# A change to a kernel

A Trainium2 kernel in raw Bass. Each change is traced through the code before it is run; then its result is given, and at the end why.

## The reference

~~~python
import numpy as np
import jax
import jax.numpy as jnp
def _softmax(x, axis=-1):
    return jax.nn.softmax(x, axis=axis)
def _gelu(x):
    return jax.nn.gelu(x, approximate=True)
def _silu(x):
    return jax.nn.silu(x)
def _sigmoid(x):
    return jax.nn.sigmoid(x)
def _layernorm(x, axis=-1, eps=1e-05):
    m = jnp.mean(x, axis=axis, keepdims=True)
    v = jnp.var(x, axis=axis, keepdims=True)
    return (x - m) / jnp.sqrt(v + eps)
def _scatter_add(tgt, idx, src, axis=0):
    return tgt.at[idx].add(src)
def _segment_sum(src, seg, n):
    return jax.ops.segment_sum(src, seg, n)
kernel_name = 'mk_gnn_ffn_d1_gnn_r8_0d09bc'
def setup_inputs(seed: int=0):
    np.random.seed(seed)
    _w = jnp.asarray
    def _rec_inputs():
        import jax
        import jax.numpy as jnp
        _gk = jax.random.key(seed)
        x = -0.000125 + 0.9999 * jax.random.normal(jax.random.fold_in(_gk, 1), (8192, 512), jnp.float32)
        src = jax.random.randint(jax.random.fold_in(_gk, 2), (131072,), 0, 8192, jnp.int32)
        dst = jax.random.randint(jax.random.fold_in(_gk, 3), (131072,), 0, 8192, jnp.int32)
        _o = jnp.argsort(dst, stable=True)
        src = src[_o]
        dst = dst[_o]
        edge_weight = jax.random.uniform(jax.random.fold_in(_gk, 12), (131072,), jnp.float32, 0.0, 0.999998)
        return (x, src, dst, edge_weight)
    x, src, dst, edge_weight = _rec_inputs()
    def _L0_gnn_setup():
        import jax, jax.numpy as jnp
        import numpy as np
        N_NODES = 8192
        N_EDGES = 65536
        FEAT_DIM = 512
        EMBED_DIM = 512
        key = jax.random.key(seed)
        k1, k2, k3, k4, k5 = jax.random.split(key, 5)
        x = jax.random.normal(k1, (N_NODES, FEAT_DIM), dtype=jnp.float32)
        limit = float(np.sqrt(6.0 / (EMBED_DIM + FEAT_DIM)))
        weight = jax.random.uniform(k2, (EMBED_DIM, FEAT_DIM), dtype=jnp.float32, minval=-limit, maxval=limit)
        row = jax.random.randint(k3, (N_EDGES,), 0, N_NODES, dtype=jnp.int64)
        col = jax.random.randint(k4, (N_EDGES,), 0, N_NODES, dtype=jnp.int64)
        vals = jax.random.uniform(k5, (N_EDGES,), dtype=jnp.float32)
        return {'x': x, 'weight': weight, 'row': row, 'col': col, 'vals': vals}
    _L0_gnn_all = _L0_gnn_setup()
    _L0_gnn_in = {k: v for k, v in _L0_gnn_all.items() if k in ('weight',)}
    del _L0_gnn_all
    def _L0_ffn_setup():
        import jax, jax.numpy as jnp
        import numpy as np
        MARK_AX = 0
        OP_MUL = 1
        OPCODE_BASE = 2
        ALU_LO, ALU_HI = (64, 80)
        AX_CARRY_LO, AX_CARRY_HI = (96, 112)
        OUTPUT_LO, OUTPUT_HI = (128, 144)
        NIB_A, NIB_B, RESULT, OP_START = (0, 1, 2, 3)
        GE_DIM = 160
        N_POS = 8
        N_LAYERS = 7
        OPCODE = 27
        def _decode_nibble(x16):
            return jnp.argmax(x16 > 0.5, axis=-1).astype(x16.dtype)
        key = jax.random.key(seed)
        k1, k2, k3 = jax.random.split(key, 3)
        x_bd = jax.random.uniform(k1, (4, 1024, 512), dtype=jnp.float32)
        W = jax.random.normal(k2, (N_LAYERS, GE_DIM, GE_DIM), dtype=jnp.float32) * 0.05
        b = jax.random.normal(k3, (N_LAYERS, GE_DIM), dtype=jnp.float32) * 0.01
        return {'x_bd': x_bd, 'W': W, 'b': b}
    _L0_ffn_all = _L0_ffn_setup()
    _L0_ffn_in = {k: v for k, v in _L0_ffn_all.items() if k in ('W', 'b')}
    del _L0_ffn_all
    return {'x': x, 'src': src, 'dst': dst, 'edge_weight': edge_weight, 'L0_gnn_weight': _L0_gnn_in['weight'], 'L0_ffn_W': _L0_ffn_in['W'], 'L0_ffn_b': _L0_ffn_in['b']}
def reference(x, src, dst, edge_weight, L0_gnn_weight, L0_ffn_W, L0_ffn_b):
    import jax
    import jax.numpy as jnp
    def _L0_gnn_ref(x, weight, row, col, vals):
        import jax, jax.numpy as jnp
        import numpy as np
        N_NODES = 8192
        N_EDGES = 65536
        FEAT_DIM = 512
        EMBED_DIM = 512
        h = jnp.einsum('nf,ef->ne', x, weight)
        msgs = vals[:, None] * h[col]
        out = jax.ops.segment_sum(msgs, row, num_segments=N_NODES)
        return out
    def _L0_ffn_ref(x_bd, W, b):
        import jax, jax.numpy as jnp
        import numpy as np
        MARK_AX = 0
        OP_MUL = 1
        OPCODE_BASE = 2
        ALU_LO, ALU_HI = (64, 80)
        AX_CARRY_LO, AX_CARRY_HI = (96, 112)
        OUTPUT_LO, OUTPUT_HI = (128, 144)
        NIB_A, NIB_B, RESULT, OP_START = (0, 1, 2, 3)
        GE_DIM = 160
        N_POS = 8
        N_LAYERS = 7
        OPCODE = 27
        def _decode_nibble(x16):
            return jnp.argmax(x16 > 0.5, axis=-1).astype(x16.dtype)
        B, S, D = x_bd.shape
        mask = (x_bd[..., MARK_AX] >= 0.5) & (x_bd[..., OP_MUL] >= 0.5)
        a_lo = _decode_nibble(x_bd[..., ALU_LO:ALU_LO + 16])
        a_hi = _decode_nibble(x_bd[..., ALU_HI:ALU_HI + 16])
        b_lo = _decode_nibble(x_bd[..., AX_CARRY_LO:AX_CARRY_LO + 16])
        b_hi = _decode_nibble(x_bd[..., AX_CARRY_HI:AX_CARRY_HI + 16])
        op_val = x_bd[..., OPCODE_BASE + OPCODE]
        x_ge = jnp.zeros((B, S, N_POS, GE_DIM), dtype=x_bd.dtype)
        x_ge = x_ge.at[..., 0, NIB_A].set(a_lo)
        x_ge = x_ge.at[..., 1, NIB_A].set(a_hi)
        x_ge = x_ge.at[..., 0, NIB_B].set(b_lo)
        x_ge = x_ge.at[..., 1, NIB_B].set(b_hi)
        x_ge = x_ge.at[..., :, OP_START + OPCODE].set(op_val[..., None])
        h = x_ge
        for i in range(N_LAYERS):
            h = jnp.einsum('bspd,ed->bspe', h, W[i]) + b[i]
            if i < N_LAYERS - 1:
                h = jax.nn.relu(h)
        res_lo = jnp.clip(jnp.round(h[..., 0, RESULT]), 0, 15).astype(jnp.int32)
        res_hi = jnp.clip(jnp.round(h[..., 1, RESULT]), 0, 15).astype(jnp.int32)
        m = mask[..., None].astype(x_bd.dtype)
        add_lo = 2.0 * jax.nn.one_hot(res_lo, 16, dtype=x_bd.dtype) * m
        add_hi = 2.0 * jax.nn.one_hot(res_hi, 16, dtype=x_bd.dtype) * m
        out = x_bd.at[..., OUTPUT_LO:OUTPUT_LO + 16].add(add_lo)
        out = out.at[..., OUTPUT_HI:OUTPUT_HI + 16].add(add_hi)
        return out
    x = x + _L0_gnn_ref(_layernorm(x, axis=-1), L0_gnn_weight, src, dst, edge_weight)
    x = x + _L0_ffn_ref(_layernorm(x, axis=-1)[None], L0_ffn_W, L0_ffn_b)[0]
    return x
_drawn_inputs = setup_inputs
def setup_inputs(seed=0):
    import zlib
    import numpy as np
    out = dict(_drawn_inputs(seed))
    spreads = {}
    factors = {}
    for name, (base, spread) in spreads.items():
        noise = np.random.default_rng([zlib.crc32(name.encode()), seed]).standard_normal(out[name].shape)
        drawn = base * np.exp(spread * noise) if base else spread * noise
        out[name] = jnp.asarray(drawn.astype(out[name].dtype))
    for name, factor in factors.items():
        out[name] = (out[name] * factor).astype(out[name].dtype)
    return out
~~~

## The kernel

This version passes the check below. Parts that the changes do not touch are left out, as marked.

~~~python
from contextlib import ExitStack
from itertools import chain, islice
import concourse.bass as bass
from concourse import mybir
F32 = mybir.dt.float32
I32 = mybir.dt.int32
I16 = mybir.dt.int16
BF16 = mybir.dt.bfloat16
ALU = mybir.AluOpType
ACT = mybir.ActivationFunctionType
AX_X = mybir.AxisListType.X
def gnn_ffn(nc, x, src, dst, edge_weight, gnn_w, ffn_w, ffn_b, out):
    P = 128
    N, D = x.shape
    E = src.shape[0]
    T = N // P
    KD = D // P
    PARTS = 4
    NC = E // (P * PARTS)
    NS = NC + T - 1
    NSP = NC + T
    AHEAD = 8
    MORE = 2 * AHEAD
# ... lines 24 to 36 stand in the diff
    GH = G // 2
    GP = 96
    LH = L - 2
    NT = 4
# ... lines 41 to 46 left out
    GS = 216
# ... lines 48 to 54 left out
    def sort_slots():
# ... lines 56 to 76 left out
        for what in ("maxima", "counts", "rows"):
            yield what + " summed", 0, 0
            for _ in range(TURN_SLOTS):
                yield "rest", 0, 0
            yield what, 0, 0
    TURNS = 2 * (QB - 7) - 1
    SORT_SLOTS = list(sort_slots())
# ... lines 84 to 92 stand in the diff
        for g in range(2):
            for at, (what, _, _) in enumerate(SORT_SLOTS):
                if g and vector > end - 12.0 and not is_open:
                    head = at
# ... lines 97 to 106 left out
                vector += vector_times.get(what, 0.0)
                inverts.append(0)
                while b < LOADS and (vector > start + (b * LT + 1) * tile or what in ON_TENSOR and b <= n // LT):
                    inverts[-1], b = inverts[-1] + 1, b + 1
        inverts[-1] += LOADS - b
# ... lines 112 to 125 stand in the diff
        def sb(name, shape, dt=F32):
            return ctx.enter_context(nc.sbuf_tensor(name, shape, dt))
        def sem(name):
            return ctx.enter_context(nc.semaphore(name))
        h_dram = nc.dram_tensor("h_rows", [N, D], F32, kind="Internal").ap()
        x1 = sb("x1", [P, T, D])
        EARLY = 2 * LH * 2 * GP + 4 * GP + 4 * 2 * GS
        AT_S = RING * D
        AT_EARLY = AT_S + SR * P
# ... lines 135 to 141 stand in the diff
            at = [start]
            def carve(n, dt=F32):
                at[0] += n
                assert at[0] <= end, (at[0], end)
                v = region[:, at[0] - n:at[0]]
                return v if dt == F32 else v.bitcast(dt)
            return carve
        carve = carver(0, AT_IOTA)
        w_load = carve(KD * D).rearrange("p (k f) -> p k f", k=KD)
# ... lines 151 to 156 left out
        carve = carver(AT_EARLY, AT_IOTA)
        all_fwT = carve(2 * LH * 2 * GP)[0:GP, :]
        fwT = all_fwT.rearrange("p (h l e) -> p h l e", h=2, l=LH)
        all_fw_in = carve(4 * GP)[0:GP, :]
# ... lines 161 to 163 left out
        iota_n = region[:, AT_IOTA:AT_DATA].bitcast(I16)
        carve = carver(AT_DATA, AT_SORT)
        dst_i = [carve(NC, I32) for _ in range(PARTS)]
        src_f = [carve(NC) for _ in range(PARTS)]
# ... lines 168 to 177 stand in the diff
        chunk_end = carve(NC).bitcast(I32)
        tile_end = carve(T).bitcast(I32)
        carve = carver(0, AT_EARLY)
# ... lines 181 to 200 left out
        carve = carver(AT_IOTA, AT_DATA)
        wide = max(SLOTS + P, PASSES * GS)
        both = carve(wide)
# ... lines 204 to 214 left out
        ident = sb("ident", [P, P])
        before = sb("before", [P, P])
# ... lines 217 to 225 left out
        w_sum = sb("w_sum", [P, 2 * KD])
# ... lines 227 to 235 left out
        bias = sb("bias", [GP, 2, L - 1])
        fw_out = sb("fw_out", [GP, 2])
        b_out = sb("b_out", [1, 1])
        psum = ctx.enter_context(nc.psum_tensor("psum", [P, 8 * D], F32))
        banks = psum[:, 0:AGG * D].rearrange("p (t f) -> p t f", t=AGG)
        def bank(i, n=1):
            return psum[:, i * D:(i + n) * D]
        XT_BANK, LOW_BANK, KEY_BANK, WEIGHT_BANK = 4, 4, 6, 7
        turned_keys = bank(KEY_BANK)[:, 0:NC]
        turned_weights = bank(WEIGHT_BANK)[:, 0:NC]
        counted = bank(WEIGHT_BANK)[:, NC:NC + T + 1]
        s_w = sem("w_loaded")
        s_edge = [[sem(f"{what}_loaded{g}") for what in ("src", "dst", "weight")] for g in range(PARTS)]
        s_x = [sem(f"x_loaded{i}") for i in range(LOADS)]
        s_const = sem("constants")
        s_v = sem("vector_steps")
        s_sort = [sem(f"sort_steps{g}") for g in range(PARTS)]
        s_turn_k = [sem(f"keys_turned_psum{g}") for g in range(PARTS)]
        s_turn_w = [sem(f"weights_turned_psum{g}") for g in range(PARTS)]
        s_key_in = [sem(f"keys_turned{g}") for g in range(PARTS)]
        s_wgt_in = [sem(f"weights_turned{g}") for g in range(PARTS)]
# ... lines 257 to 260 left out
        s_sum, s_wmean, s_wc = sem("row_sums"), sem("w_means"), sem("w_centred")
        s_wtr, s_wev = sem("w_transposed"), sem("w_evacuated")
# ... lines 263 to 265 left out
        s_hst = [sem(f"h_stored{u}") for u in range(4)]
# ... lines 267 to 275 left out
        s_fz = sem("ffn_in_cleared")
# ... lines 277 to 300 left out
        def counters(eng, *names):
            found = [ctx.enter_context(eng.register(name)) for name in names]
# ... lines 303 to 308 left out
        def ranges(g, i):
            first, last = max(0, i - NC + 1), min(T - 1, i)
            return ({"min_val": g * T + 1 + first, "max_val": g * T + 1 + last},
                    {"min_val": g * NC + 1 + i - last, "max_val": g * NC + 1 + i - first})
        def not_below_zero(eng, loaded, wanted):
            for of, to in zip(loaded, wanted):
# ... lines 315 to 321 stand in the diff
                if what == "turn":
                    if turns == turn:
                        break
                    turns += 1
# ... lines 326 to 340 left out
        def _(sp):
            def load_edges(g):
                for to, given, done_by in zip((src_f[g].bitcast(I32), dst_i[g], weight[g]), (src, dst, edge_weight), s_edge[g]):
                    sp.dma_start(to, given.rearrange("(g p t) -> g p t", g=PARTS, p=P)[g]).then_inc(done_by, 16)
            def load_x(i):
# ... lines 346 to 375 stand in the diff
            def landed(c):
                sp.wait_ge(s_gat[c % RING], 16 * (c // RING + 1))
                sp.sem_inc(s_landed, 1)
            def free(c):
                g, i = divmod(c, NC)
                if i == 0:
                    sp.wait_ge(s_tab, g + 1)
                if i % MORE == 0:
                    sp.reg_load(ends, chunk_end[row_of(g), i:i + MORE])
# ... lines 385 to 396 stand in the diff
                for k in range(h * (QT // NH), (h + 1) * (QT // NH)):
                    t = slice(k * NH, (k + 1) * NH)
                    sp.wait_ge(s_hot, k + 1)
                    sp.dma_start(out_v[:, t, 0:late], x1[:, t, 0:late]).then_inc(s_out, 16)
            for h in range(QUARTERS):
                t = slice(h * QT, (h + 1) * QT)
                sp.wait_ge(s_y, (h + 1) * QT)
                sp.dma_start(out_v[:, t, late:D], x1[:, t, late:D]).then_inc(s_out, 16)
# ... lines 405 to 407 left out
            sp.wait_ge(s_out, 16 * (QUARTERS + T // NH))
        @block.gpsimd
        def _(pool):
# ... lines 411 to 425 stand in the diff
            for c in range(CH):
                g, i = divmod(c, NC)
                if c >= RING:
                    pool.wait_ge(s_free, c - RING + 1)
# ... lines 430 to 434 left out
                ).then_inc(s_gat[c % RING], 16)
            for h in range(QUARTERS):
# ... lines 437 to 439 left out
                for n in range(h * QT, (h + 1) * QT):
                    pool.tensor_scalar(x1[:, n, :], x1[:, n, :], gain[:, n:n + 1], shift[:, n:n + 1],
                                       ALU.mult, ALU.add).then_inc(s_y, 1)
        @block.scalar
        def _(act):
            act.preload_act_table(ACT.Sqrt)
            act.wait_ge(s_w, 16)
            sums = [0]
            def row_sum(a, func, bias, into):
                if sums[0] > 1:
                    act.wait_ge(s_sum, sums[0] - 1)
                act.activation(junk[:, sums[0] % 2, :], a, func, bias=bias, accum_out=into).then_inc(s_sum, 1)
                sums[0] += 1
            for k in range(KD):
                row_sum(w_load[:, k, :], ACT.Copy, 0.0, w_sum[:, k:k + 1])
# ... lines 455 to 461 stand in the diff
                act.wait_ge(s_x[n // LT], 16)
                row_sum(x1[:, n, :], ACT.Copy, 0.0, x_sum[:, n:n + 1])
            def x_means(b):
# ... lines 465 to 474 left out
            def w_out(k):
                act.wait_ge(s_wtr, k + 1)
                act.activation(wT[:, k, :], bank(k), ACT.Copy).then_inc(s_wev, 1)
            def xT_out(n):
                act.wait_ge(s_tr, n + 1)
                if n >= 2:
                    act.wait_ge(s_mm, n - 1)
                act.activation(xT[:, n % 2, :, :].rearrange("p k n -> p (k n)"), bank(XT_BANK + n % 2), ACT.Copy
                               ).then_inc(s_tev, 1)
            def h_rows_out(n):
                act.wait_ge(s_mm, n + 1)
                if n % LT == 0:
                    act.wait_ge(s_rstd, n // LT + 1)
                if n >= 4:
                    act.wait_ge(s_hst[n % 4], 16 * (n // 4))
                act.activation(h_out[:, n % 4, :], bank(n % 4), ACT.Copy, scale=x_rstd[:, n:n + 1]).then_inc(s_hev, 1)
            turned_out = [0, 0]
            def turn_out(g):
                turn = turned_out[g]
                turned_out[g] += 1
                buffer = progress(turn)[1]
# ... lines 496 to 502 stand in the diff
                        turn_out(g)
            def statistics():
                for b in range(LOADS):
                    for n in range(b * LT, (b + 1) * LT):
# ... lines 507 to 514 left out
                    yield
            known = statistics()
            def some_statistics(units):
# ... lines 518 to 536 stand in the diff
                act.activation(bank((u + 1) % AGG), x1[:, u % T, :], ACT.Copy).then_inc(s_seed, 1)
            ends = counters(act, *[f"tile_end{k}" for k in range(AHEAD)])
            ended = counters(act, "tile_ended")
# ... lines 540 to 542 left out
            for u in range(PARTS * T):
# ... lines 544 to 549 left out
                act.wait_ge(s_const, 7)
                act.wait_ge(s_done, ended[0])
                if g < PARTS - 1:
                    act.activation(x1[:, n, :], bank((u + 1) % AGG), ACT.Copy).then_inc(s_agg, 1)
                else:
                    act.activation(x1[:, n, :], bank((u + 1) % AGG), ACT.Copy, accum_out=all_sum[:, n:n + 1]).then_inc(s_agg, 1)
                if u + AGG < PARTS * T:
                    seed(u + AGG)
                if g == PARTS - 1:
# ... lines 559 to 561 left out
                    act.activation(neg_mean[:, :], all_sum[:, n:n + 1], ACT.Copy, scale=-1.0 / D).then_inc(s_ev, 1)
# ... lines 563 to 569 left out
            for l in range(LH):
                for h in range(2):
                    last = act.activation(fwT[0:GH, h, l, :].rearrange("p (s e) -> p s e", s=2)[:, :, 0:GH],
# ... lines 573 to 576 left out
            base = [ctx.enter_context(act.register(f"abase{i}")) for i in range(NT)]
            layers, single = counters(act, "layers_wanted", "act_alone")
# ... lines 579 to 587 left out
            def layers_of_pass(between):
                for l in range(L - 1):
                    act.reg_add(layers, layers, 1)
                    for e in range(2):
                        act.wait_ge(s_fs[e], layers)
                        act.activation(act_f[:, l % 2, e, :], bank(2 * (l % 2) + e)[0:GP, 0:2 * GS], ACT.Relu,
                                       bias=bias[:, e, l:l + 1]).then_inc(s_fa[e], 1)
# ... lines 595 to 613 left out
        def _(dve):
            steps = [0]
            def step(ins):
# ... lines 617 to 620 left out
            dve.wait_ge(s_const, 2)
            dve.tensor_copy(part_f[:, :], part_i[:, :])
            step(dve.tensor_scalar(odd_i[:, :], part_i[:, :], 1, None, ALU.bitwise_and))
            step(dve.tensor_scalar(odd_sign[:, 1:2], odd_i[:, :], 2.0, -1.0, ALU.mult, ALU.add))
# ... lines 625 to 633 stand in the diff
                    if what == "pack":
                        dve.wait_ge(s_edge[g][0], 16)
                        dve.tensor_scalar(keys[1].bitcast(I32), src_f[g].bitcast(I32), KEY, 0x3C000000,
                                          ALU.logical_shift_left, ALU.bitwise_or).then_inc(s_sort[g], 1)
                        dve.wait_ge(s_edge[g][1], 16)
                        dve.wait_ge(s_sort[g], 1)
                        dve.tensor_tensor(keys[0].bitcast(I32), keys[1].bitcast(I32), dst_i[g], ALU.bitwise_or
                                          ).then_inc(s_sort[g], 1)
                        dve.wait_ge(s_edge[g][2], 16)
                        done += 2
                    elif what == "flip":
                        a = keys[now]
                        dve.wait_ge(s_sort[g], done)
                        if k == 1:
                            v = a.rearrange("p (b q) -> p b q", q=4)[:, :, 2:4]
                            dve.tensor_scalar(v, v, -1.0, None, ALU.mult).then_inc(s_sort[g], 1)
                        elif k < 7:
                            u = 1 << (k - 1)
                            v = a.rearrange("p (b q) -> p b q", q=4 * u)[:, :, u:3 * u]
                            dve.tensor_scalar(v, v, -1.0, None, ALU.mult).then_inc(s_sort[g], 1)
                        elif k == 7:
                            v = a.rearrange("p (b s q) -> p b s q", s=2, q=64)
                            dve.tensor_scalar(v[:, :, 0, :], v[:, :, 0, :], odd_sign[:, 0:1], None, ALU.mult)
                            dve.tensor_scalar(v[:, :, 1, :], v[:, :, 1, :], odd_sign[:, 1:2], None, ALU.mult
                                              ).then_inc(s_sort[g], 1)
                        else:
                            u = 1 << (k - 8)
                            v = a.rearrange("p (b q) -> p b q", q=min(4 * u, NC))[:, :, u:min(3 * u, NC)]
                            dve.tensor_scalar(v, v, -1.0, None, ALU.mult).then_inc(s_sort[g], 1)
# ... lines 663 to 700 stand in the diff
                                          ).then_inc(s_index, 1)
                    elif what == "source":
                        src_i = keys[1 - now].bitcast(I32)
                        step(dve.tensor_scalar(src_i, keys[now].bitcast(I32), KEY, N - 1,
# ... lines 705 to 716 left out
                    elif what == "counts":
                        dve.wait_ge(s_const, 7)
# ... lines 719 to 727 left out
                    elif what == "rows":
                        dve.wait_ge(s_stair[g], 3)
                        r = row_of(g)
                        for cols, summed in ((slice(0, NC), turned_keys[r, :]), (slice(NC, NSP), counted[r, 0:T])):
                            dve.tensor_scalar(tile_of[r, cols], summed, float(g * T + 1), None, ALU.add)
                        dve.scalar_tensor_tensor(chunk_end[r, :], turned_weights[r, :], float(g * NS + 1),
                                                 iota_n[r, 0:NC], ALU.add, ALU.add).then_inc(s_tab, 1)
# ... lines 735 to 746 stand in the diff
            minus_tile, of_step = counters(dve, "dve_minus_tile", "dve_chunk")
            def build(g, i):
                if i % MORE == 0:
                    dve.reg_load(walk, tile_of[row_of(g), i:i + MORE])
                of_tile, of_chunk = ranges(g, i)
                dve.reg_alu(minus_tile, walk[i % MORE], -1, ALU.mult)
                dve.reg_alu(of_step, minus_tile, g * T + 1 + g * NC + 1 + i, ALU.add)
                tile = dve.snap(walk[i % MORE], **of_tile)
                chunk = dve.snap(of_step, **of_chunk)
                slot = g * NS + i
                if slot >= SR:
                    dve.wait_ge(s_done, slot + 1 - SR)
                dve.scalar_tensor_tensor(spread[:, slot % SR, :], iota_n[:, bass.ds((tile - (g * T + 1)) * P, P)],
                                         src_f[g][:, bass.ds(chunk - (g * NC + 1), 1)],
# ... lines 761 to 777 stand in the diff
                dve.memset(cleared, 0.0)
            dve.memset(zero_row[:, :], 0.0)
            dve.memset(upto[:, :], 0.0).then_inc(s_rese, 1)
# ... lines 781 to 783 left out
            def done(ins):
# ... lines 785 to 791 left out
            dve.tensor_scalar(gain[:, :], all_rstd[:, :], 1.0, None, ALU.add).then_inc(s_gain, 1)
# ... lines 793 to 851 left out
            def add_hots(h):
                for half in range(QT // NH):
                    k = h * (QT // NH) + half
                    t = slice(k * NH, (k + 1) * NH)
                    for g in range(NH // NT):
                        dve.wait_ge(s_sp, k * (NH // NT) + g + 1)
                        for i in range(NT):
                            n = k * NH + g * NT + i
                            last = dve.scalar_tensor_tensor(junk_b[:, i * P:(i + 1) * P], iota_p[:, :], place[:, n:n + 1],
# ... lines 861 to 876 left out
                    dve.tensor_tensor(x1[:, t, OUT0:OUT0 + 32], x1[:, t, OUT0:OUT0 + 32],
                                      hot.rearrange("p t s j -> p t (s j)"), ALU.add).then_inc(s_hot, 1)
# ... lines 879 to 891 left out
                    find_features(h + 2)
                answers(h)
# ... lines 894 to 905 stand in the diff
                if n >= 2:
                    pe.wait_ge(s_tev, n - 1)
                for k in range(KD):
                    last = pe.transpose(bank(XT_BANK + n % 2)[:, k * P:(k + 1) * P], x1[:, n, k * P:(k + 1) * P], ident[:, :])
                last.then_inc(s_tr, 1)
            def multiply(n):
                pe.wait_ge(s_tev, n + 1)
                if n < 4:
                    pe.wait_ge(s_wev, KD)
                else:
                    pe.wait_ge(s_hev, n - 3)
                for k in range(KD):
                    last = pe.matmul(bank(n % 4), xT[:, n % 2, k, :], wT[:, k, :], start=(k == 0), stop=(k == KD - 1))
                last.then_inc(s_mm, 1)
# ... lines 920 to 935 stand in the diff
                pe.wait_ge(s_sort[g], steps)
                for b in range(NC // P):
                    last = pe.transpose(bank(KEY_BANK)[:, b * P:(b + 1) * P], keys[buffer][:, b * P:(b + 1) * P], ident[:, :])
                last.then_inc(s_stair[g], 1)
            def sum_counts(g):
# ... lines 941 to 945 left out
                for b in range(blocks):
                    last = pe.matmul(counted[0:T, T:T + 1], below[:, b * T:(b + 1) * T], ones[:, 0:1],
                                     start=(b == 0), stop=(b == blocks - 1))
                last.then_inc(s_stair[g], 1)
            def sum_rows(g):
                buffer = progress(TURNS)[1]
# ... lines 952 to 956 left out
            turned = [0] * PARTS
            def of_sort(g, what):
                if what == "turn":
                    turn_edges(g, turned[g])
                    turned[g] += 1
                elif what == "maxima summed":
                    turn_maxima(g)
                elif what == "counts summed":
                    sum_counts(g)
# ... lines 966 to 973 stand in the diff
                    if tile == n:
                        of_sort(g, what)
# ... lines 976 to 978 left out
            def add_step(g, i):
                if i == 0:
                    pe.wait_ge(s_tab, g + 1)
                if i % MORE == 0:
                    pe.reg_load(walk, tile_of[row_of(g), i:i + MORE])
                tile = walk[i % MORE]
                pe.reg_alu(minus_tile, tile, -1, ALU.mult)
                pe.reg_alu(chunk, minus_tile, g * T + 1 + g * NC + 1 + i, ALU.add)
                pe.reg_alu(chunk_wanted, chunk, 0, ALU.max)
                pe.reg_alu(tile_wanted, tile, 0, ALU.max)
                slot = g * NS + i
                pe.wait_ge(s_op, slot + 1)
                pe.wait_ge(s_landed, chunk_wanted)
                pe.wait_ge(s_seed, tile_wanted)
                pe.matmul(banks[:, bass.ds(pe.snap(tile_wanted) % AGG, 1), :].rearrange("p t f -> p (t f)"),
# ... lines 994 to 1005 stand in the diff
            pe.wait_ge(s_fw, 32)
            for l in range(LH):
                for d in range(2):
                    for e in range(2):
                        o = l * D + d * G + e * GH
                        last = pe.transpose(psum[0:GH, o:o + GH], fw_load[:, e, l, d * GH:(d + 1) * GH],
                                            ident[0:GH, 0:GH])
            last.then_inc(s_fwt, 1)
            pe.wait_ge(s_win, 16 * 12)
            pe.wait_ge(s_fb, 16 * 5)
            base = [ctx.enter_context(pe.register(f"pbase{i}")) for i in range(NT)]
            layers, pass_no, single = counters(pe, "layers_done", "passes_done", "pe_alone")
            def rank_quarter(h):
# ... lines 1019 to 1023 left out
                pe.matmul(bank(7)[:, QT:2 * QT], ones[:, :], marked[:, t], start=True, stop=True).then_inc(s_rank2, 1)
            def pack_tiles(h, g):
# ... lines 1026 to 1029 left out
                for i in range(NT):
                    last = pe.matmul(bank(5 + 2 * (g % 2))[0:5, i * P:(i + 1) * P], f_in[:, k * NT + i, :],
                                     slot_hot[:, g * NT + i, :], start=True, stop=True)
                last.then_inc(s_pk, 1)
            def spread_tiles(h, g):
# ... lines 1035 to 1037 left out
                for i in range(NT):
                    b = pe.snap(base[i], min_val=0, max_val=SLOTS)
                    last = pe.matmul(bank(6)[:, i * P:(i + 1) * P], ones_b[:, :], answer[:, bass.ds(b, P)],
                                     start=True, stop=True)
                last.then_inc(s_sp, 1)
            def one_pass(slots, between):
                for l in range(L - 1):
                    if l:
                        pe.reg_add(layers, layers, 1)
                    for e in range(2):
                        to = bank(2 * (l % 2) + e)[0:GP, 0:2 * GS]
                        rows = slice(e * GP, (e + 1) * GP)
                        if l == 0:
                            for s in range(2):
                                last = pe.matmul(to[:, s * GS:(s + 1) * GS], fw_in[:, s, rows], packed[:, slots],
                                                 start=True, stop=True)
                        else:
                            for d in range(2):
                                if e == 0:
                                    pe.wait_ge(s_fa[d], layers)
                                last = pe.matmul(to, fwT[:, d, l - 1, rows], act_f[:, (l - 1) % 2, d, :],
# ... lines 1059 to 1113 left out
~~~

## The check

Each version is built for the chip and then run in the instruction-level simulator with its race detector on. The run must end, and the outputs must be finite and agree with the reference within bounds. A version can fail by a data race, a semaphore race, a deadlock, NaN or inf, wrong values, a read of memory that it has not written, or a refusal by the build. The simulator fills memory that was never written with NaN and refuses most reads of bytes that still belong to an earlier tile. The race detector takes semaphore waits and drains, with what follows from them, as order. Queue order serves between TensorE's matmuls and transposes, except in the row-tile case below; on another engine it does not order a compute instruction's write after an earlier compute instruction's read, whatever the distance. It also counts as data races, when nothing orders them, two engines on one PSUM bank and 32-partition quadrant, reads included; two matmuls from different row tiles of one tiling mode into one bank and quadrant; and two Pool instructions in which different Q7 cores both read or both write the same 16 partitions, the cores being counted from each operand's start partition. A wait on an engine's compute instruction covers its earlier compute instructions. Most reads of SBUF or PSUM bytes last written under another tensor's name are refused, padding included.

## Change 1, to the kernel above

~~~diff
--- before.py
+++ after.py
@@ -24,13 +24,14 @@
     CH = PARTS * NC
     KEY = 13
     QB = (NC * P).bit_length() - 1
-    RING = 8
+    RING = 10
     SR = 8
     AGG = 4
     BEHIND = 2
     TURN_SLOTS = 6
     FFN_AT = 16
     LOADS = 16
+    FIRST_LOADS = 6
     LT = T // LOADS
     LAST_STEPS = 12
     L, G = ffn_w.shape[0], ffn_w.shape[1]
@@ -84,9 +85,9 @@
     ON_TENSOR = ("turn", "maxima summed", "counts summed", "rows summed")
     assert sum(what == "turn" for what, _, _ in SORT_SLOTS) == TURNS
     def plan():
-        vector_times = {"pack": 6.0, "flip": 0.3, "keys": 0.6, "weights": 0.85, "turned": 1.9, "maxima": 2.5,
+        vector_times = {"pack": 6.0, "flip": 0.3, "keys": 0.65, "weights": 0.65, "turned": 1.9, "maxima": 2.5,
                         "counts": 2.0, "rows": 2.0, "index": 0.4, "source": 0.8}
-        turn, tile, start = 0.9, 3.75, 24.0
+        turn, tile, start = 0.9, 3.86, 15.5
         vector, tensor, n, behind, inverts, b = 3.0, start, 0, [], [], 0
         end = start + T * tile + turn * (TURNS + 3)
         head, is_open = 0, False
@@ -112,14 +113,18 @@
         return behind, inverts, head
     BEHIND_TILE, INVERTS, HEAD = plan()
     HEAD_TURNS = sum(what == "turn" for what, _, _ in SORT_SLOTS[:HEAD])
-    def slots_with_steps(g):
-        left = SORT_SLOTS[HEAD if g == 0 else 0:] if g + 1 < PARTS else []
-        share = {"keys": 1.0, "weights": 1.0, "turned": 1.2, "flip": 0.4, "rest": 0.5}
-        room = (NS - LAST_STEPS) / max(1.0, sum(share.get(what, 0.7) for what, _, _ in left))
-        found, at = [0] * NS, 0.0
-        for what, _, _ in left:
-            found[int(at * room)] += 1
-            at += share.get(what, 0.7)
+    def slots_with_steps():
+        left = [(g, slot) for g in range(1, PARTS) for slot in SORT_SLOTS[HEAD if g == 1 else 0:]]
+        def share(what):
+            return {"keys": 1.0, "weights": 0.9, "turned": 0.9, "flip": 0.4, "rest": 0.5}.get(what, 0.7)
+        shares = [share(what) for _, (what, _, _) in left]
+        room = ((PARTS - 1) * NS - LAST_STEPS) / sum(shares)
+        found, at = [0] * (PARTS * NS), 0.0
+        for (g, _), of_one in zip(left, shares):
+            step = int(at * room)
+            assert step < g * NS - LAST_STEPS
+            found[step] += 1
+            at += of_one
         return found
     ctx = ExitStack()
     with ctx:
@@ -135,7 +140,7 @@
         AT_IOTA = AT_EARLY + EARLY
         AT_DATA = AT_IOTA + N // 2
         AT_SORT = AT_DATA + PARTS * 3 * NC
-        AT_TAB = AT_SORT + 3 * NC + NC // 2
+        AT_TAB = AT_SORT + 4 * NC
         REGION = AT_TAB + NSP + NC + T
         region = sb("region", [P, REGION])
         def carver(start, end):
@@ -168,10 +173,10 @@
         weight = [carve(NC) for _ in range(PARTS)]
         carve = carver(AT_SORT, AT_TAB)
         keys = [carve(NC), carve(NC)]
-        rest = carve(NC + NC // 2)
+        rest = carve(2 * NC)
         swaps = [rest[:, i * NC // 2:(i + 1) * NC // 2].bitcast(I32) for i in range(2)]
-        low_kept = rest[:, NC:NC + NC // 2]
-        below = low_kept
+        other_weights = rest[:, NC:2 * NC]
+        below = other_weights[:, 0:NC // P * T]
         over = rest[0:T, 0:NSP]
         carve = carver(AT_TAB, REGION)
         tile_of = carve(NSP).bitcast(I32)
@@ -315,7 +320,10 @@
                 eng.reg_alu(to, of, 0, ALU.max)
         def row_of(g):
             return slice(32 * g, 32 * g + 1)
-        SORT_STEPS = {"pack": 2, "flip": 1, "keys": 3, "weights": 3}
+        SORT_STEPS = {"pack": 2, "flip": 1, "keys": 3, "weights": 2}
+        BY_SCALAR = (TURNS, HEAD_TURNS) + (0,) * (PARTS - 2)
+        def weights_of(g):
+            return weight[g], other_weights
         def progress(turn):
             steps = turns = buffer = 0
             for what, _, _ in SORT_SLOTS:
@@ -346,30 +354,37 @@
                 n = T // LOADS
                 sp.dma_start(x1[:, i * n:(i + 1) * n, :],
                              x[i * n * P:(i + 1) * n * P, :].rearrange("(t p) f -> p t f", p=P)).then_inc(s_x[i], 16)
+            sp.dma_start(w_load, gnn_w.rearrange("(k p) f -> p k f", p=P)).then_inc(s_w, 16)
             load_edges(0)
-            sp.dma_start(w_load, gnn_w.rearrange("(k p) f -> p k f", p=P)).then_inc(s_w, 16)
-            for i in range(LOADS):
+            for i in range(FIRST_LOADS):
                 load_x(i)
-            for g in range(1, PARTS):
-                load_edges(g)
             for n in range(T):
                 sp.wait_ge(s_hev, n + 1)
                 sp.dma_start(h_dram[n * P:(n + 1) * P, :], h_out[:, n % 4, :]).then_inc(s_hst[n % 4], 16)
+                batch, left = divmod(n, LT)
+                if left == 0 and FIRST_LOADS + batch < LOADS:
+                    load_x(FIRST_LOADS + batch)
+                elif left == 0 and 0 < FIRST_LOADS + batch - LOADS + 1 < PARTS:
+                    load_edges(FIRST_LOADS + batch - LOADS + 1)
             def load_ffn():
                 sp.wait_ge(s_fz, 4)
                 for h in range(2):
                     sp.dma_start(fw_load[:, h, :, :], ffn_w[1:L - 1, h * GH:(h + 1) * GH, :].rearrange("l e d -> e l d")
                                  ).then_inc(s_fw, 16)
+                    yield
                 with nc.allow_non_contiguous_dma(reason="columns of the first layer, and the biases: a few hundred words"):
                     for r, s, c in ((0, 0, IN_A), (2, 0, IN_B), (4, 0, IN_OP), (1, 1, IN_A), (3, 1, IN_B), (4, 1, IN_OP)):
                         for h in range(2):
                             sp.dma_start(fw_in[r:r + 1, s, h * GP:h * GP + GH], ffn_w[0:1, h * GH:(h + 1) * GH, c]
                                          ).then_inc(s_win, 16)
+                            yield
                     for h in range(2):
                         e = slice(h * GH, (h + 1) * GH)
                         sp.dma_start(bias[0:GH, h, :], ffn_b[0:L - 1, e].rearrange("l e -> e l")).then_inc(s_fb, 16)
+                        yield
                         sp.dma_start(fw_out[0:GH, h:h + 1], ffn_w[L - 1, RESULT:RESULT + 1, e].rearrange("a e -> e a")
                                      ).then_inc(s_fb, 16)
+                        yield
                     sp.dma_start(b_out[:, :], ffn_b[L - 1:L, RESULT:RESULT + 1]).then_inc(s_fb, 16)
             ends = counters(sp, *[f"chunk_end{k}" for k in range(MORE)])
             ended = counters(sp, "chunk_ended")
@@ -385,12 +400,13 @@
                 not_below_zero(sp, ends[i % MORE:i % MORE + 1], ended)
                 sp.wait_ge(s_done, ended[0])
                 sp.sem_inc(s_free, 1)
+            ffn = load_ffn()
             for c in range(CH):
                 landed(c)
                 if c >= BEHIND:
                     free(c - BEHIND)
-                if c == FFN_AT:
-                    load_ffn()
+                if c >= FFN_AT and c % 2 == 0:
+                    next(ffn, None)
             out_v = out.rearrange("(t p) f -> p t f", p=P)
             late = OUT0 + 32
             def store_hots(h):
@@ -411,15 +427,15 @@
             pool.iota(iota_p[:, :], [[1, P]], base=0, channel_multiplier=0,
                       allow_small_or_imprecise_dtypes=True).then_inc(s_const, 1)
             pool.iota(part_i[:, :], [[0, 1]], base=0, channel_multiplier=1).then_inc(s_const, 1)
+            pool.iota(iota_n, [[1, N]], base=0, channel_multiplier=0,
+                      allow_small_or_imprecise_dtypes=True).then_inc(s_const, 1)
             pool.memset(ones[:, :], 1.0).then_inc(s_const, 1)
-            pool.wait_ge(s_const, 3)
+            pool.wait_ge(s_const, 4)
             pool.affine_select(out=ident[:, :], in_=ones[:, :], compare_op=ALU.is_equal, fill=0.0, base=0,
                                pattern=[[1, P]], channel_multiplier=-1).then_inc(s_const, 1)
             pool.affine_select(out=before[:, :], in_=ones[:, :], compare_op=ALU.is_gt, fill=0.0, base=0,
                                pattern=[[1, P]], channel_multiplier=-1).then_inc(s_const, 1)
             pool.iota(rev[:, :], [[0, 4], [-1, 16]], base=16, channel_multiplier=0,
-                      allow_small_or_imprecise_dtypes=True).then_inc(s_const, 1)
-            pool.iota(iota_n, [[1, N]], base=0, channel_multiplier=0,
                       allow_small_or_imprecise_dtypes=True).then_inc(s_const, 1)
             for u in range(4):
                 pool.wait_ge(s_hst[u], 16 * (T // 4))
@@ -455,7 +471,7 @@
             act.wait_ge(s_sum, sums[0])
             act.activation(w_sum[:, KD:2 * KD], w_sum[:, 0:KD], ACT.Copy, scale=-1.0 / D).then_inc(s_wmean, 1)
             act.wait_ge(s_wmean, 1)
-            for k in range(KD):
+            for k in range(KD // 2):
                 act.activation(w_load[:, k, :], w_load[:, k, :], ACT.Identity, bias=w_sum[:, KD + k:KD + k + 1]
                                ).then_inc(s_wc, 1)
             def x_sums(n):
@@ -496,7 +512,7 @@
                 act.wait_ge(s_turn_k[g], turn + 1)
                 act.activation(keys[buffer], turned_keys, ACT.Copy).then_inc(s_key_in[g], 1)
                 act.wait_ge(s_turn_w[g], turn + 1)
-                act.activation(weight[g], turned_weights, ACT.Copy).then_inc(s_wgt_in[g], 1)
+                act.activation(weights_of(g)[buffer], turned_weights, ACT.Copy).then_inc(s_wgt_in[g], 1)
             def turns_out(n):
                 for tile, g, what in BEHIND_TILE:
                     if tile == n and what == "turn":
@@ -518,19 +534,25 @@
                 for _ in range(units):
                     next(known, None)
             act.wait_ge(s_v, 1)
+            xT_out(0)
             for k in range(KD):
                 w_out(k)
+            xT_out(1)
             some_statistics(LT)
-            xT_out(0)
+            xT_out(2)
             some_statistics(LT + 2)
+            xT_out(3)
             for n in range(T):
-                if n:
+                if n > 3:
                     xT_out(n)
-                    h_rows_out(n - 1)
-                    turns_out(n - 1)
-                some_statistics(3)
-            h_rows_out(T - 1)
-            turns_out(T - 1)
+                if n > 1:
+                    h_rows_out(n - 2)
+                    turns_out(n - 2)
+                if n > 2:
+                    some_statistics(4 if n == 3 else 3)
+            for n in range(T - 2, T):
+                h_rows_out(n)
+                turns_out(n)
             def seed(u):
                 if u >= AGG:
                     act.wait_ge(s_agg, u - AGG + 1)
@@ -625,9 +647,12 @@
             step(dve.tensor_scalar(odd_sign[:, 0:1], odd_sign[:, 1:2], -1.0, None, ALU.mult))
             def sort_edges(g):
                 done = turns = now = half = 0
+                weights = weights_of(g)
+                keys_now, weights_now = keys[0], weights[0]
+                def both(a, j):
+                    return a.rearrange("p (b s d) -> p b s d", s=2, d=1 << (j if j < 7 else j - 7))
                 def pairs(a, j):
-                    v = a.rearrange("p (b s d) -> p b s d", s=2, d=1 << (j if j < 7 else j - 7))
-                    return v[:, :, 0, :], v[:, :, 1, :]
+                    return both(a, j)[:, :, 0, :], both(a, j)[:, :, 1, :]
                 def single(a, j):
                     return a.rearrange("p (b d) -> p b d", d=1 << (j if j < 7 else j - 7))
                 for what, k, j in SORT_SLOTS:
@@ -663,38 +688,40 @@
                         done += 1
                         dve.wait_ge(s_sort[g], done)
                     elif what == "keys":
-                        low, high = pairs(keys[now], j)
+                        low, high = pairs(keys_now, j)
                         to_low, to_high = pairs(keys[1 - now], j)
-                        low_w, high_w = pairs(weight[g], j)
                         swap = single(swaps[half], j)
-                        kept = single(low_kept, j)
                         dve.wait_ge(s_sort[g], done - 1)
                         dve.tensor_tensor(swap, low, high, ALU.is_gt).then_inc(s_sort[g], 1)
-                        if turns:
+                        if turns > BY_SCALAR[g]:
+                            dve.wait_ge(s_turn_w[g], turns)
+                        elif turns:
                             dve.wait_ge(s_wgt_in[g], turns)
                         dve.wait_ge(s_sort[g], done)
-                        dve.tensor_copy(kept, low_w).then_inc(s_sort[g], 1)
+                        dve.tensor_copy(weights[1 - now], weights_now).then_inc(s_sort[g], 1)
                         dve.wait_ge(s_sort[g], done + 1)
                         dve.tensor_tensor(to_low, low, high, ALU.min).then_inc(s_sort[g], 1)
                         done += 3
                     elif what == "weights":
                         dve.wait_ge(s_sort[g], done - 1)
-                        dve.copy_predicated(low_w, swap, high_w).then_inc(s_sort[g], 1)
+                        dve.tensor_tensor(to_high, low, high, ALU.max).then_inc(s_sort[g], 1)
                         dve.wait_ge(s_sort[g], done)
-                        dve.tensor_tensor(to_high, low, high, ALU.max).then_inc(s_sort[g], 1)
-                        dve.wait_ge(s_sort[g], done + 1)
-                        dve.copy_predicated(high_w, swap, kept).then_inc(s_sort[g], 1)
-                        done += 3
+                        dve.copy_predicated(both(weights[1 - now], j),
+                                            swap.unsqueeze(2).to_broadcast(both(weights_now, j).shape),
+                                            both(weights_now, j)[:, :, ::-1, :]).then_inc(s_sort[g], 1)
+                        done += 2
                         now = 1 - now
                         half = 1 - half
+                        keys_now, weights_now = keys[now], weights[now]
                     elif what == "turned":
                         turns += 1
-                        if turns > (TURNS, HEAD_TURNS, 0, 0)[g]:
+                        if turns <= BY_SCALAR[g]:
+                            dve.wait_ge(s_key_in[g], turns)
+                        else:
+                            weights_now = turned_weights
                             dve.wait_ge(s_turn_k[g], turns)
-                            dve.tensor_copy(keys[now], turned_keys).then_inc(s_key_in[g], 1)
-                            dve.wait_ge(s_turn_w[g], turns)
-                            dve.tensor_copy(weight[g], turned_weights).then_inc(s_wgt_in[g], 1)
-                        dve.wait_ge(s_key_in[g], turns)
+                            dve.tensor_copy(keys_now, turned_keys).then_inc(s_key_in[g], 1)
+                            dve.wait_ge(s_key_in[g], turns)
                     elif what == "index":
                         dve.wait_ge(s_sort[g], done)
                         dve.tensor_scalar(dst_i[g], keys[now].bitcast(I32), N - 1, None, ALU.bitwise_and
@@ -735,12 +762,19 @@
                         dve.wait_ge(s_tab, g + 1)
                     yield what
             inverted = [0]
+            centred = [False]
             def invert(b):
                 dve.wait_ge(s_sd, b + 1)
                 dve.reciprocal(x_rstd[:, b * LT:(b + 1) * LT], x_sd[:, b * LT:(b + 1) * LT]).then_inc(s_rstd, 1)
                 inverted[0] += 1
             second = sort_edges(1)
             for what, ready in zip(chain(sort_edges(0), islice(second, HEAD)), INVERTS):
+                if not centred[0]:
+                    dve.wait_ge(s_wmean, 1)
+                    for k in range(KD // 2, KD):
+                        dve.tensor_scalar(w_load[:, k, :], w_load[:, k, :], w_sum[:, KD + k:KD + k + 1], None, ALU.add
+                                          ).then_inc(s_wc, 1)
+                    centred[0] = True
                 for _ in range(ready):
                     invert(inverted[0])
             walk = counters(dve, *[f"dve_tile{k}" for k in range(MORE)])
@@ -761,17 +795,16 @@
                                          weight[g][:, bass.ds(chunk - (g * NC + 1), 1)].to_broadcast([P, P]),
                                          ALU.is_equal, ALU.mult).then_inc(s_op, 1)
             dve.wait_ge(s_mm, T)
-            for g in range(PARTS):
-                following = second if g == 0 else sort_edges(g + 1)
-                for i, slots in enumerate(slots_with_steps(g)):
-                    build(g, i)
-                    for _ in range(slots):
-                        next(following)
-                    if g == 0 and i == SR:
-                        for u in range(4):
-                            dve.wait_ge(s_hst[u], 16 * (T // 4))
-                        for cleared in (all_fwT, all_fw_in, bias.rearrange("p h l -> p (h l)"), fw_out[:, :]):
-                            dve.memset(cleared, 0.0).then_inc(s_fz, 1)
+            for u in range(4):
+                dve.wait_ge(s_hst[u], 16 * (T // 4))
+            following = chain(second, *[sort_edges(g) for g in range(2, PARTS)])
+            for at, slots in enumerate(slots_with_steps()):
+                build(*divmod(at, NS))
+                for _ in range(slots):
+                    next(following)
+                if at == SR:
+                    for cleared in (all_fwT, all_fw_in, bias.rearrange("p h l -> p (h l)"), fw_out[:, :]):
+                        dve.memset(cleared, 0.0).then_inc(s_fz, 1)
             go, = counters(dve, "dve_live")
             dve.wait_ge(s_ev, 2 * T)
             for cleared in (packed, answer):
@@ -894,12 +927,13 @@
             add_hots(QUARTERS - 1)
         @block.tensor
         def _(pe):
-            pe.wait_ge(s_const, 4)
-            pe.wait_ge(s_wc, KD)
-            for k in range(KD):
-                for j in range(KD):
-                    last = pe.transpose(bank(k)[:, j * P:(j + 1) * P], w_load[:, j, k * P:(k + 1) * P], ident[:, :])
-                last.then_inc(s_wtr, 1)
+            pe.wait_ge(s_const, 5)
+            def turn_w():
+                pe.wait_ge(s_wc, KD)
+                for k in range(KD):
+                    for j in range(KD):
+                        last = pe.transpose(bank(k)[:, j * P:(j + 1) * P], w_load[:, j, k * P:(k + 1) * P], ident[:, :])
+                    last.then_inc(s_wtr, 1)
             def turn_x(n):
                 if n % LT == 0:
                     pe.wait_ge(s_x[n // LT], 16)
@@ -920,16 +954,17 @@
             def turn_edges(g, turn):
                 steps, buffer = progress(turn)
                 pe.wait_ge(s_sort[g], steps - 1)
-                if turn or g:
-                    pe.wait_ge(s_key_in[g if turn else g - 1], turn if turn else TURNS)
+                if 0 < turn <= BY_SCALAR[g]:
+                    pe.wait_ge(s_key_in[g], turn)
                 for b in range(NC // P):
                     last = pe.transpose(bank(KEY_BANK)[:, b * P:(b + 1) * P], keys[buffer][:, b * P:(b + 1) * P], ident[:, :])
                 last.then_inc(s_turn_k[g], 1)
                 pe.wait_ge(s_sort[g], steps)
-                if turn or g:
-                    pe.wait_ge(s_wgt_in[g if turn else g - 1], turn if turn else TURNS)
+                if 0 < turn <= BY_SCALAR[g]:
+                    pe.wait_ge(s_wgt_in[g], turn)
                 for b in range(NC // P):
-                    last = pe.transpose(bank(WEIGHT_BANK)[:, b * P:(b + 1) * P], weight[g][:, b * P:(b + 1) * P], ident[:, :])
+                    last = pe.transpose(bank(WEIGHT_BANK)[:, b * P:(b + 1) * P],
+                                        weights_of(g)[buffer][:, b * P:(b + 1) * P], ident[:, :])
                 last.then_inc(s_turn_w[g], 1)
             def turn_maxima(g):
                 steps, buffer = progress(TURNS)
@@ -966,8 +1001,10 @@
                 elif what == "rows summed":
                     sum_rows(g)
             turn_x(0)
+            turn_x(1)
+            turn_w()
             for n in range(T):
-                if n + 1 < T:
+                if 0 < n < T - 1:
                     turn_x(n + 1)
                 multiply(n)
                 for tile, g, what in BEHIND_TILE:
@@ -994,12 +1031,12 @@
                           spread[:, slot % SR, :],
                           gathered[:, bass.ds(pe.snap(chunk_wanted) % RING, 1), :].rearrange("p s f -> p (s f)"),
                           start=False, stop=True, skip_group_check=True).then_inc(s_done, 1)
-            for g in range(PARTS):
-                following = islice(SORT_SLOTS, HEAD if g == 0 else 0, None)
-                for i, slots in enumerate(slots_with_steps(g)):
-                    add_step(g, i)
-                    for what, _, _ in islice(following, slots):
-                        of_sort(g + 1, what)
+            following = chain.from_iterable(((g, what) for what, _, _ in SORT_SLOTS[HEAD if g == 1 else 0:])
+                                            for g in range(1, PARTS))
+            for at, slots in enumerate(slots_with_steps()):
+                add_step(*divmod(at, NS))
+                for of_part, what in islice(following, slots):
+                    of_sort(of_part, what)
             assert turned == [TURNS] * PARTS
             go, = counters(pe, "pe_live")
             pe.wait_ge(s_x1, 1)
~~~

### Trace

1. The diff, in order.
- RING 8→10, FIRST_LOADS=6.
- plan() timings change; slots_with_steps becomes one list over parts 1–3.
- AT_TAB grows by NC/2; `low_kept` becomes `other_weights`, and `below` is a slice of it.
- SORT_STEPS "weights" 3→2; BY_SCALAR and weights_of are new.
- SP: w first, six x loads, then x and edge loads paced by s_hev; load_ffn is a generator.
- Pool: iota_n moves to third place on s_const.
- ACT: half of the centring goes to DVE; turn_out writes `weights_of(g)[buffer]`; xT_out and h_rows_out are reordered.
- DVE: weights ping-pong, may be read from PSUM bank 7; s_hst waits move before the builds.
- PE: s_const 5, turn_w later, bank-reuse waits keyed on BY_SCALAR, one slot chain.

2. Does s_const still name the right writers? Order is iota_p 1, part_i 2, iota_n 3, ones 4, ident 5, before 6, rev 7. Pool waits 4 before reading `ones`. PE's wait of 5 covers ident, DVE's 2 covers part_i, and waits of 7 cover all. Closed.

3. Space. NC=256, T=64, LH=5: EARLY=1920+384+1728=4032 words. AT_S=5120, AT_EARLY=6144, AT_IOTA=10176, AT_DATA=14272, AT_SORT=17344, AT_TAB=18368, REGION=19008 words = 76032 B. x1 is 131072 B; ident and before add 1024: 208128 B. Against about 208 KiB usable, as the Trainium skill's SBUF page puts it, about 4,700 B remain for small tensors, some in left-out lines. Growth is 4608 B. Of these, iota_p and ones are 512 B each. The total cannot be closed, but looks feasible.

4. `pe.snap(chunk_wanted) % RING` now divides by 10 instead of 8. The values stay in 0..9 of a ten-slot buffer. Whether a non-power-of-two remainder lowers is not shown. Other uses of RING are Python arithmetic. Ring progress: gather c needs s_free c-9, given by free(c-10) in SP's trip c-8, which needs landed(c-8), an earlier gather. No cycle.

5. `spread` moves from word 4096 to 5120, onto other early buffers (lines 151–156 left out). Who still uses them? The waits `dve.wait_ge(s_hst[u], 16 * (T // 4))` now stand before the first build. Those DMAs followed s_hev 64, so ACT's earlier instructions and the matmuls it waited on are covered. Closed by that loop.

6. Weight centring. ACT handles k=0,1, DVE k=2,3, both after s_wmean; ACT's row sums precede s_wmean. PE waits s_wc for KD=4, met only by all four increments. DVE does it after the pack slot, which waits only on the part-0 edge loads. Closed.

7. One compare stage, with done=d. is_gt after d-1 (previous max complete) reads keys_now and writes the other half of swaps. Wait d covers the previous copy_predicated; then `dve.tensor_copy(weights[1 - now], weights_now)` rewrites the buffer it read. Wait d+1; min writes keys[1-now], whose last readers finished by d. done=d+3. Wait d+2: copy finished; max. Wait d+3; copy_predicated, whose mask and target are ready. done=d+5, and SORT_STEPS gives 3+2. Values: target is a copy, and where swap holds it takes the partner through `[:, :, ::-1, :]`, mask broadcast over s. Shapes are (p, b, 2, d) throughout. Right.

8. Does the final weight land in weight[g]? QB=15, so 15·16/2=120 stages: even, now=0. The builds read weight[g]. Before turn 0 there are 28 stages, even too. `below` overlays other_weights only after "index" waits on done, and DVE's rows wait `s_stair[g], 3` precedes the next sort. Closed.

9. PSUM on vector turns: weights_now = turned_weights. The copy is preceded by `dve.wait_ge(s_turn_w[g], turns)`; copy_predicated follows. PE next writes bank 7 after `pe.wait_ge(s_sort[g], steps)`, which includes that copy_predicated; it writes bank 6 after steps-1, later than the waited key copy. For scalar turns, turn index t from 1 to BY_SCALAR waits key_in and wgt_in ≥ t, which covers ACT's reads of the turn before. For turn 0 of part g the removed waits are replaced: s_sort[g] follows DVE's rows reads of the previous part, and DVE itself waited ACT's last wgt_in in the stages after it. One data input from PSUM, mask in SBUF. No bank race.

10. ACT order at the start: xT_out(0), w_out 0–3, xT_out(1), statistics, xT_out(2) (s_tr 3, s_mm 1), xT_out(3) (s_tr 4, s_mm 2). PE: turn_x 0, 1, turn_w, multiply 0, turn_x 2, multiply 1, turn_x 3. All satisfiable. n=63: xT_out(63) needs turn_x(63) in trip 62; it exists. Multiply(n) needs h_rows_out(n-4), long done.

11. turns_out is one tile later: turns_out(m) now follows xT_out(m+2), hence PE's ops at tile m. Two dependent turns at one tile would hang. Does plan() permit it? The first turn falls near 3+6+28·1.3≈46 µs, tile 8, so the prologue is clear. Between turns DVE spends at least 1.9+1.3 µs, so a plan that moves to a later tile until tensor time passes vector time separates them; that placement is in lines 97–106, left out. Turns at adjacent tiles are safe: turns_out(m) needs only turn_x(m+2), issued before tile m+1's ops.

12. Paced loads. Load 6 follows s_hev 1; statistics reach batch 6 around n=19. Load 15 follows h_rows_out(36), ACT n=38; statistics need it near n=48. Edges 1–3 come at n=40, 44, 48; pack of part 1 comes near 226 µs, about tile 50, after enough inverts. Units: 4+6+4+180=194 against about 160. Closed.

13. slots_with_steps: NS=319, 945 positions. `assert step < g * NS - LAST_STEPS` needs part 1's remaining share at about 96% or less of a full sort; HEAD supplies that, its exact value depending on left-out lines. DVE and PE consume the same lists; the table is written before the last yield, so build(g, 0) finds it.

14. load_ffn has 16 yields and a tail, 17 calls, all met on even c from 16. It waits s_fz first; DVE gives that at step 8, independent of SP beyond c=16.

15. No printed line gives a fault. The riskiest new access is DVE reading bank 7 directly across a stage, closed by `pe.wait_ge(s_sort[g], steps)`. Left open are the remainder by 10, the space margin, turn placement and the assertion. The forecast is a pass.

Verdict before the run: it passes the check (chance of passing: 71 in 100).

### Result

The version gave wrong values.

~~~text
output 0 (8192, 512): relative error 4.565e-01 (under 2e-2 is asked for); farthest at (6093, 81): -0.43210476636886597 for 33.9732551574707
~~~

## Trying a fix

The message gives a relative error of 4.565e-01 against 2e-2 and, at (6093, 81), -0.432 beside 33.97: finite values, no race. Step 8 counts 120 compare stages. `TURNS = 2 * (QB - 7) - 1` is 15, while k=8..15 with two turns each would make 16. So likely (the slot list is left out) the last merge stops after j=14..7, leaving order within a chunk free: 105+8=113 stages, odd. The change's weight ping-pong then ends in `other_weights`, whereas `build` reads `weight[g]`, one stage stale. A swap there leaves about half of the edges with another edge's weight. Repair must end in `weight[g]`. The first turn passes through PSUM, so the two buffers can change roles there without a copy; turns 1 to 14 and ACT's evacuation must follow.

~~~diff
--- before.py
+++ after.py
@@ -323,6 +323,6 @@
         SORT_STEPS = {"pack": 2, "flip": 1, "keys": 3, "weights": 2}
         BY_SCALAR = (TURNS, HEAD_TURNS) + (0,) * (PARTS - 2)
-        def weights_of(g):
-            return weight[g], other_weights
+        def weights_of(g, turns):
+            return (other_weights, weight[g]) if turns else (weight[g], other_weights)
         def progress(turn):
             steps = turns = buffer = 0
@@ -513,5 +513,5 @@
                 act.activation(keys[buffer], turned_keys, ACT.Copy).then_inc(s_key_in[g], 1)
                 act.wait_ge(s_turn_w[g], turn + 1)
-                act.activation(weights_of(g)[buffer], turned_weights, ACT.Copy).then_inc(s_wgt_in[g], 1)
+                act.activation(weights_of(g, turn + 1)[buffer], turned_weights, ACT.Copy).then_inc(s_wgt_in[g], 1)
             def turns_out(n):
                 for tile, g, what in BEHIND_TILE:
@@ -648,5 +648,5 @@
             def sort_edges(g):
                 done = turns = now = half = 0
-                weights = weights_of(g)
+                weights = weights_of(g, 0)
                 keys_now, weights_now = keys[0], weights[0]
                 def both(a, j):
@@ -716,4 +716,6 @@
                     elif what == "turned":
                         turns += 1
+                        weights = weights_of(g, turns)
+                        weights_now = weights[now]
                         if turns <= BY_SCALAR[g]:
                             dve.wait_ge(s_key_in[g], turns)
@@ -965,5 +967,5 @@
                 for b in range(NC // P):
                     last = pe.transpose(bank(WEIGHT_BANK)[:, b * P:(b + 1) * P],
-                                        weights_of(g)[buffer][:, b * P:(b + 1) * P], ident[:, :])
+                                        weights_of(g, turn)[buffer][:, b * P:(b + 1) * P], ident[:, :])
                 last.then_inc(s_turn_w[g], 1)
             def turn_maxima(g):
~~~

After turn 0 buffer index 1 is `weight[g]`, so 113 stages end there. At turn 0 PE still reads `weight[g]`; ACT or the next stage writes only after `s_turn_w` or `s_wgt_in`, so the exchange is ordered. Later turns read and write the same exchanged pair. No count or space changes. The risk is the stage count, inferred from 15 turns, and a second fault, such as the reversed view or the remainder by 10, hidden behind this one. Chance of passing: 87 in 100.

The patched version passed the check.

The pass confirms that each part's sort makes an odd number of compares, since with an even one this patch would end in `other_weights`. It does not show the count of 113, which rests on the left-out slot list and was a guess at it. The patched version was not run on a chip. The patch cures the fault, adds no wait or copy, and keeps the whole change. No printed line shows another place to mend.

## Why change 1 failed

Buffers that swap roles at every stage end where the parity of the stage count puts them, and later code has to read that one. The rule comes from the kernel's code: each "weights" slot ends with `now = 1 - now`, while the builds always read `weight[g]`. Before the change both predicated copies worked in place on `weight[g]`, so parity did not matter. No wait is broken, and a chip would compute the same wrong weights.

The trace in hindsight. Step 8 asked the right question and answered it with a wrong count: "QB=15, so 15·16/2=120 stages: even, now=0." It assumed a full bitonic network while the slot list was not in view, although the printed `TURNS` did not fit one.

The odd turn count leaves the data in the orientation where a column is a chunk, which the builds need when they take one column of `src_f[g]`. That was a second printed sign that the sort does not end with the stages j = 6 to 0.

"The builds read weight[g]" was correct and, joined to the right parity, would have exposed the fault. Step 7 covers one stage correctly but says nothing about where the last one ends. Step 15 repeated the error by finding no fault.

Step 14 also miscounts, without effect on the result: `load_ffn` has 2 + 12 + 4 = 18 yields and so takes 19 calls, which the even values of `c` from 16 still supply.

To carry over. When an in-place update becomes a ping-pong between two buffers, count the stages actually emitted, checking against related constants such as the turn count, and confirm that the last one writes the buffer later code reads.
